# A change to a kernel

A Trainium2 kernel in Tile. Each change is traced through the code before it is run; then its result is given, and at the end why.

## The inputs

From the reference program:

~~~python
kernel_name = 'mk_macaron_d1_jaxref_r4_6a38c8'
~~~

The reference program's inputs, by name, type and shape:

~~~text
L0_attn_resid: float32 [2, 1024, 1024]
L0_attn_Wq: float32 [1024, 1024]
L0_attn_Wk: float32 [1024, 256]
L0_attn_Wv: float32 [1024, 256]
L0_attn_Wo: float32 [1024, 1024]
L0_ffn_gate_w: float32 [8, 1024]
L0_ffn_base_w: float32 [1024, 1024]
L0_ffn_base_b: float32 [1024]
L0_ffn_lora_A: float32 [8, 16, 1024]
L0_ffn_lora_B: float32 [8, 1024, 16]
~~~

## The kernel

This version passes the check below.

~~~python
from collections import deque
from contextlib import ExitStack
import concourse.bass as bass
import concourse.tile as tile
from concourse import mybir
from concourse.masks import make_identity
from concourse._compat import with_exitstack
FP = mybir.dt.float32
HP = mybir.dt.float16
I32 = mybir.dt.int32
AF = mybir.ActivationFunctionType
ALU = mybir.AluOpType
AX = mybir.AxisListType
B, T, D = 2, 1024, 1024
NH, NKV, DH, GRP = 32, 8, 32, 4
E, R = 8, 16
P = 128
KB = D // P
NT = B * T // P
TPB = T // P
EPS = 1e-5
XS = 1024.0
MROW = 32768.0
NEG = 57344.0
LATE = TPB
ATT = [t for t in range(NT) if t != LATE] + [LATE]
LOOK = [6, 6, 4, 4, 3, 3, 3, 3]
BATCH = 4
SKEW = 2
AHEAD = 5
NEARLY = 3
LOFF = 2
SB, LB = 3, 2
@with_exitstack
def kernel_body(
    ctx: ExitStack,
    tc: tile.TileContext,
    x_in: bass.AP,
    wb_in: bass.AP,
    a_in: bass.AP,
    g_in: bass.AP,
    lb_in: bass.AP,
    bias_in: bass.AP,
    wq_in: bass.AP,
    wk_in: bass.AP,
    wv_in: bass.AP,
    wo_in: bass.AP,
    cos_in: bass.AP,
    sin_in: bass.AP,
    out: bass.AP,
):
    nc = tc.nc
    xf = x_in.rearrange("b t d -> (b t) d")
    of = out.rearrange("b t d -> (b t) d")
    const = ctx.enter_context(tc.tile_pool(name="const", bufs=1))
    wres = ctx.enter_context(tc.tile_pool(name="wres", bufs=1))
    small = ctx.enter_context(tc.tile_pool(name="small", bufs=SB))
    xp = ctx.enter_context(tc.tile_pool(name="xp", bufs=5))
    fpool = ctx.enter_context(tc.tile_pool(name="f32", bufs=1))
    hlp = ctx.enter_context(tc.tile_pool(name="hl", bufs=2))
    tp = ctx.enter_context(tc.tile_pool(name="tp", bufs=5))
    dram = ctx.enter_context(tc.tile_pool(name="dram", bufs=1, space=bass.MemoryType.DRAM))
    p_dense = ctx.enter_context(tc.tile_pool(name="p_dense", bufs=2, space=bass.MemoryType.PSUM))
    p_misc = ctx.enter_context(tc.tile_pool(name="p_misc", bufs=1, space=bass.MemoryType.PSUM))
    rp = ctx.enter_context(tc.tile_pool(name="rp", bufs=1))
    stat = ctx.enter_context(tc.tile_pool(name="stat", bufs=1))
    p_s1 = ctx.enter_context(tc.tile_pool(name="p_s1", bufs=2, space=bass.MemoryType.PSUM))
    p_s2 = ctx.enter_context(tc.tile_pool(name="p_s2", bufs=2, space=bass.MemoryType.PSUM))
    p_av = ctx.enter_context(tc.tile_pool(name="p_av", bufs=1, space=bass.MemoryType.PSUM))
    ident = const.tile([P, P], FP)
    make_identity(nc, ident)
    negid = const.tile([P, P], HP)
    nc.gpsimd.tensor_scalar(negid, ident, NEG, 0.0, ALU.mult, ALU.add)
    cmask = const.tile([P, P], HP)
    nc.gpsimd.memset(cmask, 0.0)
    nc.gpsimd.affine_select(
        out=cmask, in_=cmask, compare_op=ALU.is_ge, fill=-NEG, base=0,
        pattern=[[-1, P]], channel_multiplier=1,
    )
    tri = const.tile([P, E, E], FP)
    nc.gpsimd.memset(tri, 1.0)
    nc.gpsimd.affine_select(
        out=tri, in_=tri, compare_op=ALU.is_gt, fill=0.0, base=0,
        pattern=[[1, E], [-1, E]], channel_multiplier=0,
    )
    mhalf = const.tile([P, 1], FP)
    nc.gpsimd.memset(mhalf, -0.5)
    half = const.tile([P, 1], FP)
    nc.gpsimd.memset(half, 0.5)
    ones = const.tile([P, DH], FP)
    nc.gpsimd.memset(ones, 1.0)
    cosT = const.tile([P, TPB, DH // 2], FP)
    sinT = const.tile([P, TPB, DH], FP)
    bb = const.tile([P, D], FP)
    qst = [stat.tile([P, NH, P], HP, name=f"qst{j}") for j in range(2)]
    kst = stat.tile([P, NKV, P], HP)
    kts = stat.tile([P, TPB + 1, NKV, P], HP)
    vas = stat.tile([P, TPB + 2, NKV, DH], FP)
    wss = [stat.tile([P, 2, KB // 2, 512], HP, name=f"ws{j}") for j in range(3)]
    nc.gpsimd.memset(kst[:, :, 3 * DH : 3 * DH + 2], -MROW)
    nc.gpsimd.memset(kst[:, :, 3 * DH + 2 :], 0.0)
    xts, Ts = {}, {}
    pinned = [True]
    def pin(ins):
        if pinned[0]:
            tc.keep_in_program_order(ins)
    late = {}
    def load_x(t):
        xt = xp.tile([P, D], FP, name="xt")
        pin(nc.sync.dma_start(out=xt, in_=late["x"] if t == LATE and late else xf[bass.ts(t, P), :]))
        xts[t] = xt
    load_x(0)
    wb = wres.tile([P, 2, 2, KB, 512], HP)
    ag = wres.tile([P, 2, KB, P + E], HP)
    lbh = wres.tile([P, D], HP)
    lbl = wres.tile([P, D], HP)
    wstr = dram.tile([5, 2, P, 2, KB // 2, 512], HP)
    HK = KB // 2
    S, INV = {}, {}
    stream = deque()
    stage_ctx = ExitStack()
    stg = stage_ctx.enter_context(tc.tile_pool(name="stg", bufs=1))
    junk = stg.tile([P, 1, HK, 512], HP, name="junk").to_broadcast([P, 2, HK, 512])
    def piece(slot, srcs, h, eng):
        if slot < 0:
            st = wss[slot].rearrange("p a k n -> p (a k n)").bitcast(FP)
            st = st.rearrange("p (k n) -> p k n", n=512)
        elif slot >= 3:
            st = (qst + [kts[:, HK : 2 * HK]])[slot - 3]
            st = st.rearrange("p k h c -> p (k h c)" if slot == 5 else "p h c -> p (h c)")
            st = st.bitcast(FP).rearrange("p (k n) -> p k n", n=512)
        else:
            st = stg.tile([P, HK, 512], FP, name=f"st{slot}")
        c = 0
        for src in srcs:
            n = src.shape[1]
            ins = eng.dma_start(
                out=st[:, :, c : c + n],
                in_=src[h * (D // 2) : (h + 1) * (D // 2), :].rearrange("(k p) n -> p k n", p=P),
            )
            pin(ins)
            c += n
        return st
    def squares(aps, junk):
        am = small.tile([P, 2], FP, name="am")
        for j, (ap, jk) in enumerate(zip(aps, junk)):
            nc.scalar.activation(jk, ap, AF.Square, accum_out=am[:, j : j + 1])
        return am
    def pow2(am, name, least=None):
        sq = small.tile([P, 1], FP, name="sq")
        nc.vector.tensor_tensor(sq, am[:, 0:1], am[:, 1:2], ALU.add)
        nc.vector.tensor_scalar(sq, sq, 2.0**-120, 2.0**120, ALU.max, ALU.min)
        every = p_s2.tile([P, GRP, P], FP, name="s2")[:, 0, :]
        nc.tensor.matmul(every, lhsT=sq.to_broadcast([P, P]), rhs=ident, start=True, stop=True)
        ar = small.tile([P, 1], FP, name="ar")
        nc.vector.tensor_reduce(ar, every, AX.X, ALU.max)
        nc.gpsimd.tensor_tensor(ar, ar, half, ALU.pow)
        e = small.tile([P, 1], FP, name="e")
        nc.vector.tensor_scalar(e.bitcast(I32), ar.bitcast(I32), 0x7F800000, None, ALU.bitwise_and)
        if least is not None:
            nc.vector.tensor_tensor(e, e, least, ALU.max)
        tag = "_".join(map(str, name))
        s = const.tile([P, 1], FP, name="s_" + tag)
        nc.vector.reciprocal(s, e)
        nc.vector.tensor_scalar(s, s, 16384.0, None, ALU.mult)
        inv = const.tile([P, 1], FP, name="i_" + tag)
        nc.gpsimd.tensor_scalar(inv, e, 1.0 / 16384.0, 0.0, ALU.mult, ALU.add)
        S[name], INV[name] = s, inv
    marks = {}
    def split(hi, lo, src, s, k):
        if k % 4 == 3:
            nc.gpsimd.tensor_scalar(hi, src, s, 0.0, ALU.mult, ALU.add)
        else:
            nc.scalar.activation(hi, src, AF.Copy, scale=s)
        nc.vector.scalar_tensor_tensor(lo, src, s, hi, ALU.mult, ALU.subtract)
    def base_squares(n, sts):
        return squares(sts, [wb[:, n, 0, h * HK : (h + 1) * HK, :] for h in range(2)])
    def prep_base(n, sts, am):
        least = const.tile([P, 1], FP, name=f"lb{n}")
        if n == 0:
            nc.vector.scalar_tensor_tensor(least, INV["a",], 2.0**32, INV["l",], ALU.mult, ALU.mult)
        else:
            nc.vector.tensor_scalar(least, INV["b", 0], 16384.0, None, ALU.mult)
        pow2(am, ("b", n), least)
        if n == 0:
            inva2 = const.tile([P, 1], FP)
            nc.vector.scalar_tensor_tensor(inva2, INV["a",], 2.0, INV["l",], ALU.mult, ALU.mult)
            nc.vector.tensor_tensor(inva2, inva2, S["b", 0], ALU.mult)
            S["inva2"] = inva2
        for k in range(KB):
            split(wb[:, n, 0, k, :], wb[:, n, 1, k, :], sts[k // HK][:, k % HK, :], S["b", n], k)
        u = const.tile([P, 1], FP, name=f"uf{n}")
        nc.gpsimd.tensor_scalar(u, INV["b", n], 0.5 / XS, 0.0, ALU.mult, ALU.add)
        S["uf", n] = u
    def prep_gate(sts):
        pow2(squares(sts, [ag[:, 0, h * HK : (h + 1) * HK, :] for h in range(2)]), ("a",))
        for h in range(2):
            k = slice(h * HK, (h + 1) * HK)
            split(ag[:, 0, k], ag[:, 1, k], sts[h], S["a",], 0)
        cg = const.tile([P, 1], FP)
        nc.gpsimd.tensor_scalar(cg, INV["a",], 1.0 / XS, 0.0, ALU.mult, ALU.add)
        S["cg"] = cg
    def prep_lora(st):
        c = const.tile([P, 2], FP, name="sl")
        nc.vector.tensor_copy(c[:, 0:1], S["l",])
        nc.vector.scalar_tensor_tensor(c[:, 1:2], INV["b", 0], S["l",], S["b", 1], ALU.mult, ALU.mult)
        for n in range(2):
            h, s = bass.ts(n, 512), c[:, n : n + 1]
            nc.scalar.activation(lbh[:, h], st[:, h], AF.Copy, scale=s)
            nc.vector.scalar_tensor_tensor(lbl[:, h], st[:, h], s, lbh[:, h], ALU.mult, ALU.subtract)
        nc.scalar.mul(bb, bb, 0.5)
    KV = [wk_in, wv_in]
    CHUNKS = {
        2: (KV, [(("k",), 0, 256), (("v",), 256, 512)]),
        0: ([wq_in[:, 0:512]], [(("q", 0), 0, 512)]),
        1: ([wq_in[:, 512:1024]], [(("q", 1), 0, 512)]),
        3: ([wo_in[:, 0:512]], [(("o", 0), 0, 512)]),
        4: ([wo_in[:, 512:1024]], [(("o", 1), 0, 512)]),
    }
    staged, written = {}, set()
    def stage(ci, h, slot, eng):
        staged[ci, h] = piece(slot, CHUNKS[ci][0], h, eng)
    kth = kts[:, 0:HK].rearrange("p k h c -> p (k h c)")
    kth = kth.rearrange("p (a k n) -> p a k n", a=2, n=512)
    vah = vas[:, 2:].rearrange("p t g d -> p (t g d)").bitcast(HP)
    vah = vah.rearrange("p (a k n) -> p a k n", a=2, n=512)
    outs = wss + [kth, vah]
    sums = {}
    def stream_squares(ci):
        if (ci, 0) not in staged or (ci, 1) not in staged or ci in sums:
            return
        sts = [staged[ci, h] for h in range(2)]
        sums[ci] = [
            squares([st[:, :, c0:c1] for st in sts], [junk[:, j, :, 0 : c1 - c0] for j in range(2)])
            for _, c0, c1 in CHUNKS[ci][1]
        ]
    def prep_stream(ci, slots, after, keep, nxt):
        parts = CHUNKS[ci][1]
        stream_squares(ci)
        sts = [staged.pop((ci, h)) for h in range(2)]
        yield
        yield
        for (name, c0, c1), am in zip(parts, sums.pop(ci)):
            pow2(am, name)
        yield
        for h in range(2):
            sp = outs[slots[h]]
            for k in range(HK):
                for name, c0, c1 in parts:
                    split(sp[:, 0, k, c0:c1], sp[:, 1, k, c0:c1], sts[h][:, k, c0:c1], S[name], k)
                if k == 1 and nxt is not None:
                    stream_squares(nxt)
                yield
            nc.scalar.dma_start(out=wstr[ci, h], in_=sp)
            if keep:
                stream.append((ci, sp))
            if after[h]:
                stage(*after[h], nc.sync)
            yield True
    def prep_rest():
        yield from prep_stream(2, (0, 1), [(1, 0, 0), (1, 1, 1)], True, 3)
        yield from prep_stream(3, (4, 3), [(4, 0, 2), (4, 1, 5)], False, 0)
        yield from prep_stream(0, (2, 0), [None, None], True, 1)
        for j in range(2):
            nc.gpsimd.memset(qst[j][:, :, 3 * DH :], 0.0)
        yield from prep_stream(1, (1, 2), [None, None], True, 4)
        yield from prep_stream(4, (0, 1), [None, None], False, None)
    def scales():
        for n in range(2):
            c = const.tile([P, 1], FP, name=f"cs{n}")
            nc.vector.scalar_tensor_tensor(
                c, INV["q", n], 2.0**26 / (DH**0.5), INV["k",], ALU.mult, ALU.mult
            )
            S["cs", n] = c
            u = const.tile([P, 1], FP, name=f"uo{n}")
            nc.vector.scalar_tensor_tensor(
                u, INV["v",], 1024.0, INV["o", n], ALU.mult, ALU.mult
            )
            S["uo", n] = u
    class Split:
        def __init__(self, n):
            self.hl = hlp.tile([P, 2 * D], HP, name="hl")
            self.tt = tp.tile([P, 2 * KB, P], HP, name="tt")
            self.n, self.done = n, 0
        def add(self, src, act=False):
            w, i = D // self.n, self.done
            src = src[:, i * w : (i + 1) * w]
            hi = self.hl[:, 2 * i * w : (2 * i + 1) * w]
            if act:
                nc.scalar.copy(hi, src)
            else:
                nc.gpsimd.tensor_scalar(hi, src, 1.0, 0.0, ALU.mult, ALU.add)
            nc.vector.tensor_tensor(self.hl[:, (2 * i + 1) * w : (2 * i + 2) * w], src, hi, ALU.subtract)
            m = 2 * KB // self.n
            pin(
                nc.sync.dma_start_transpose(
                    out=self.tt[:, i * m : (i + 1) * m, :], in_=self.hl[:, 2 * i * w : (2 * i + 2) * w]
                )
            )
            self.done += 1
        def high(self, k):
            m = KB // self.n
            return self.tt[:, k // m * 2 * m + k % m, :]
        def low(self, k):
            m = KB // self.n
            return self.tt[:, k // m * 2 * m + m + k % m, :]
    def layernorm(xt, act=False, n=1):
        st = small.tile([P, 2, 6], FP, name="bst")
        for c in range(2):
            nc.vector.bn_stats(st[:, c, :], xt[:, bass.ts(c, 512)])
        mv = small.tile([P, 2], FP, name="mv")
        nc.vector.bn_aggr(mv, st.rearrange("p a b -> p (a b)"))
        ve = small.tile([P, 1], FP, name="ve")
        nc.gpsimd.tensor_scalar(ve, mv[:, 1:2], EPS, None, ALU.add)
        r = small.tile([P, 1], FP, name="r")
        nc.gpsimd.tensor_tensor(r, ve, mhalf, ALU.pow)
        n1 = small.tile([P, 1], FP, name="n1")
        nc.vector.scalar_tensor_tensor(n1, ve, r, r, ALU.mult, ALU.mult)
        nc.vector.tensor_scalar(n1, n1, -0.5 * XS, 1.5 * XS, ALU.mult, ALU.add)
        rs = small.tile([P, 1], FP, name="rs")
        nc.vector.tensor_tensor(rs, n1, r, ALU.mult)
        nb = small.tile([P, 1], FP, name="nb")
        nc.vector.scalar_tensor_tensor(nb, mv[:, 0:1], -1.0, rs, ALU.mult, ALU.mult)
        xn = fpool.tile([P, D], FP, name="xn")
        sp = Split(n)
        for i in range(n):
            c = bass.ts(i, D // n)
            marks["xn"] = nc.scalar.activation(xn[:, c], xt[:, c], AF.Identity, bias=nb, scale=rs)
            sp.add(xn, act)
        return sp
    def dense(ps, tt, wsel, n=512, last=True):
        for k in range(KB):
            wh, wl = wsel(k)
            th, tl = tt.high(k), tt.low(k)
            nc.tensor.matmul(ps, lhsT=th, rhs=wh, start=(k == 0), stop=False)
            nc.tensor.matmul(ps, lhsT=th, rhs=wl, start=False, stop=False)
            nc.tensor.matmul(ps, lhsT=tl, rhs=wh, start=False, stop=(last and k == KB - 1))
            if k % 2 == 1:
                yield
    turn = [2]
    def prefetch(ci):
        for h in range(2):
            w = wss[turn[0] % 3]
            turn[0] += 1
            nc.sync.dma_start(out=w, in_=wstr[ci, h])
            stream.append((ci, w))
    order = deque()
    def dense_streamed(ps, tt, ci):
        halves = []
        for h in range(2):
            c, w = stream.popleft()
            assert c == ci
            halves.append(w)
        def wsel(k):
            w = halves[k // (KB // 2)]
            return w[:, 0, k % (KB // 2), :], w[:, 1, k % (KB // 2), :]
        yield from dense(ps, tt, wsel)
        if order:
            prefetch(order.popleft())
    def ffn(xt, tt, done):
        psa = p_misc.tile([P, 512], FP, name="misc")
        yield from dense(psa[:, 0 : P + E], tt, lambda k: (ag[:, 0, k, :], ag[:, 1, k, :]))
        for n in range(2):
            c = bass.ts(n, 512)
            nc.gpsimd.tensor_tensor(xt[:, c], xt[:, c], bb[:, c], ALU.add)
        lg = small.tile([P, E], FP, name="lg")
        nc.scalar.activation(lg, psa[:, P : P + E], AF.Copy, scale=S["cg"])
        nv = small.tile([P, 1], FP, name="nv")
        nc.vector.tensor_reduce(nv, lg, AX.X, ALU.max, negate=True)
        ex = small.tile([P, E], FP, name="ex")
        nc.scalar.activation(ex, lg, AF.Exp, bias=nv)
        fe = lg.unsqueeze(1).to_broadcast([P, E, E])
        ee = lg.unsqueeze(2).to_broadcast([P, E, E])
        lw = small.tile([P, E, R], FP, name="lw", bufs=1)
        gt, eq = lw[:, :, 0:E], lw[:, :, E : 2 * E]
        nc.vector.tensor_tensor(gt, fe, ee, ALU.is_gt)
        nc.vector.tensor_tensor(eq, fe, ee, ALU.is_equal)
        nc.vector.tensor_tensor(eq, eq, tri, ALU.mult)
        nc.vector.tensor_tensor(gt, gt, eq, ALU.add)
        rk = small.tile([P, E], FP, name="rk")
        nc.vector.tensor_reduce(rk, gt, AX.X, ALU.add)
        nc.vector.scalar_tensor_tensor(ex, rk, 1.5, ex, ALU.is_lt, ALU.mult)
        sm = small.tile([P, 1], FP, name="sm")
        nc.vector.tensor_reduce(sm, ex, AX.X, ALU.add)
        nc.vector.reciprocal(sm, sm)
        nc.vector.tensor_scalar(ex, ex, sm, S["inva2"], ALU.mult, ALU.mult)
        nc.vector.tensor_tensor(
            lw, psa[:, 0:P].rearrange("p (e r) -> p e r", r=R),
            ex.unsqueeze(2).to_broadcast([P, E, R]), ALU.mult,
        )
        yield True
        psb = [None, None]
        lh = ll = None
        for n in range(2):
            ps = p_dense.tile([P, 512], FP, name="pd")
            psb[n] = ps
            yield from dense(
                ps, tt, lambda k: (wb[:, n, 0, k, :], wb[:, n, 1, k, :]), last=False
            )
            if n == 0:
                pst = p_misc.tile([P, 512], FP, name="misc")
                nc.tensor.transpose(pst[:, 0:P], lw.rearrange("p e r -> p (e r)"), ident)
                lh = small.tile([P, P], HP, name="lh", bufs=LB)
                ll = small.tile([P, P], HP, name="ll", bufs=LB)
                nc.scalar.copy(lh, pst[:, 0:P])
                nc.vector.tensor_tensor(ll, pst[:, 0:P], lh, ALU.subtract)
                yield
            c = bass.ts(n, 512)
            nc.tensor.matmul(ps, lhsT=lh, rhs=lbh[:, c], start=False, stop=False)
            nc.tensor.matmul(ps, lhsT=lh, rhs=lbl[:, c], start=False, stop=False)
            nc.tensor.matmul(ps, lhsT=ll, rhs=lbh[:, c], start=False, stop=True)
            nc.vector.scalar_tensor_tensor(xt[:, c], ps, S["uf", n], xt[:, c], ALU.mult, ALU.add)
            done(n)
            if n == 0:
                yield True
    def stage_a1(t):
        tt = layernorm(xts[t], t < 2)
        yield
        def done(n):
            if n == 1:
                Ts["x2", t] = layernorm(xts[t])
                if t == LATE:
                    late["x"] = dram.tile([P, D], FP, name="xlate")
                    nc.sync.dma_start(out=late["x"], in_=xts.pop(t))
        yield from ffn(xts[t], tt, done)
        yield True
    def rope(ps, n, nh, i):
        qs = rp.tile([P, 16, DH], FP, name="qs")[:, 0:nh, :]
        nc.scalar.activation(qs, ps.rearrange("p (h d) -> p h d", d=DH), AF.Copy, scale=2.0**-23)
        t1 = rp.tile([P, 16, DH], FP, name="t1")[:, 0:nh, :]
        t2 = rp.tile([P, 16, DH], FP, name="t2")[:, 0:nh, :]
        H = DH // 2
        nc.vector.tensor_tensor(
            t1.rearrange("p h (a d) -> p (h a) d", a=2),
            qs.rearrange("p h (a d) -> p (h a) d", a=2),
            cosT[:, i, :].unsqueeze(1).to_broadcast([P, 2 * nh, H]), ALU.mult,
        )
        nc.gpsimd.tensor_tensor(
            t2[:, :, 0:H], qs[:, :, H:DH],
            sinT[:, i, 0:H].unsqueeze(1).to_broadcast([P, nh, H]), ALU.mult,
        )
        nc.gpsimd.tensor_tensor(
            t2[:, :, H:DH], qs[:, :, 0:H],
            sinT[:, i, H:DH].unsqueeze(1).to_broadcast([P, nh, H]), ALU.mult,
        )
        nc.vector.tensor_tensor(t1, t1, t2, ALU.add)
        return t1
    KT, VA, QS, CTX, CT = {}, {}, {}, {}, {}
    def kv_out(t, ps):
        i = t % TPB
        k1 = rope(ps[:, 0:256], 256, NKV, i)
        va = vas[:, t % (TPB + 2)]
        nc.scalar.activation(
            va, ps[:, 256:512].rearrange("p (g d) -> p g d", d=DH), AF.Copy, scale=2.0**-20
        )
        VA[t] = va
        ks = kst
        nc.scalar.copy(ks[:, :, 0:DH], k1)
        nc.vector.tensor_tensor(ks[:, :, DH : 2 * DH], k1, ks[:, :, 0:DH], ALU.subtract)
        nc.vector.tensor_copy(ks[:, :, 2 * DH : 3 * DH], ks[:, :, 0:DH])
        kt = kts[:, (t + TPB) % (TPB + 1)]
        nc.sync.dma_start_transpose(out=kt, in_=ks.rearrange("p g c -> p (g c)"))
        KT[t] = kt
    def q_out(t, n, ps):
        qs = QS[t] = qst[t % 2]
        q1 = rope(ps, 512, 16, t % TPB)
        h = slice(n * 16, n * 16 + 16)
        nc.scalar.copy(qs[:, h, 0:DH], q1)
        nc.vector.tensor_tensor(qs[:, h, 2 * DH : 3 * DH], q1, qs[:, h, 0:DH], ALU.subtract)
        nc.vector.tensor_copy(qs[:, h, DH : 2 * DH], qs[:, h, 0:DH])
        ready[t] = n + 1
        if t == LATE and n == 1:
            late["q"] = dram.tile([P, NH, P], HP, name="qlate")
            nc.sync.dma_start(out=late["q"], in_=qs)
    def stage_a2(t):
        tt = Ts.pop(("x2", t))
        for ci in (2, 0, 1):
            ps = p_dense.tile([P, 512], FP, name="pd")
            yield from dense_streamed(ps, tt, ci)
            if ci == 2:
                kv_out(t, ps)
            else:
                q_out(t, ci, ps)
            yield True
    def first_a2(ts):
        tts = [Ts.pop(("x2", t)) for t in ts]
        for ci in (2, 0, 1):
            pss = [p_dense.tile([P, 512], FP, name="pd") for t in ts]
            for h in range(2):
                c, w = stream.popleft()
                assert c == ci
                for tt, ps in zip(tts, pss):
                    for k in range(HK):
                        kk = h * HK + k
                        th, tl = tt.high(kk), tt.low(kk)
                        nc.tensor.matmul(ps, lhsT=th, rhs=w[:, 0, k, :], start=(kk == 0), stop=False)
                        nc.tensor.matmul(ps, lhsT=th, rhs=w[:, 1, k, :], start=False, stop=False)
                        nc.tensor.matmul(ps, lhsT=tl, rhs=w[:, 0, k, :], start=False, stop=(kk == KB - 1))
                yield
            for t, ps in zip(ts, pss):
                if ci == 2:
                    kv_out(t, ps)
                else:
                    q_out(t, ci, ps)
    def qt_load(t, g):
        q = qtp.tile([P, GRP, P], HP, name="qt")
        nc.sync.dma_start_transpose(
            out=q, in_=QS[t][:, g * GRP : (g + 1) * GRP, :].rearrange("p h c -> p (h c)")
        )
        return q
    def unit_s1(t, g):
        b0 = t - t % TPB
        L = t - b0 + 1
        q = Ts.pop(("q1", (t, g)))
        mx = small.tile([P, TPB, GRP], FP, name="mx")
        for j in reversed(range(L)):
            ps = p_s1.tile([P, GRP, P], FP, name="s1")
            diag = j == L - 1
            off = diag and L > LOFF
            pem = diag and not off
            for h in range(GRP):
                nc.tensor.matmul(
                    ps[:, h, :], lhsT=q[0 : 3 * DH, h, :], rhs=KT[b0 + j][0 : 3 * DH, g, :],
                    start=(not pem or h == 0), stop=not pem,
                )
            if pem:
                nc.tensor.matmul(
                    ps, lhsT=negid, rhs=cmask.unsqueeze(1).to_broadcast([P, GRP, P]),
                    start=False, stop=True,
                )
            if off:
                sm = pp.tile([P, GRP, P], FP, name="sm", bufs=1)
                nc.scalar.copy(sm, ps)
                nc.gpsimd.affine_select(
                    out=sm, in_=sm, compare_op=ALU.is_ge, fill=-3.0e38, base=0,
                    pattern=[[0, GRP], [-1, P]], channel_multiplier=1,
                )
                ps = sm
            nc.vector.tensor_reduce(mx[:, j, :], ps, AX.X, ALU.max)
            yield
        if L > 1:
            m = small.tile([P, GRP], FP, name="m4")
            nc.vector.tensor_reduce(m, mx[:, 0:L, :].rearrange("p j h -> p h j"), AX.X, ALU.max)
        else:
            m = mx[:, 0, :]
        hs = slice(g * GRP, (g + 1) * GRP)
        mh = QS[t][:, hs, 3 * DH]
        ml = QS[t][:, hs, 3 * DH + 1]
        nc.vector.tensor_scalar(mh, m, 1.0 / MROW, None, ALU.mult)
        nc.vector.scalar_tensor_tensor(ml, m, 1.0 / MROW, mh, ALU.mult, ALU.subtract)
        Ts["q2", t, g] = qt_load(t, g)
    pend = deque()
    ready = {}
    avt = [None]
    class Context:
        def __init__(self):
            self.tt = tp.tile([P, 2 * KB, P], HP, name="tt")
        def high(self, k):
            return self.tt[:, k, :]
        def low(self, k):
            return self.tt[:, KB + k, :]
    def av_batch():
        t, g, L, us = pend.popleft()
        if us[0][0] == 0:
            avt[0] = p_av.tile([P, 2, P], FP, name="av")
        av = avt[0]
        prev = None
        for n, (j, p32) in enumerate(reversed(us)):
            for i, w in enumerate((VA[t - t % TPB + j][:, g, :], ones)):
                for h in range(GRP):
                    rows = slice(h * DH, (h + 1) * DH)
                    with ExitStack() as st:
                        if prev is not None:
                            st.enter_context(tc.high_priority())
                            st.enter_context(tc.issue_after(prev.ins))
                        prev = nc.tensor.matmul(
                            av[rows, i, :], lhsT=w, rhs=p32[:, h, :],
                            start=(us[0][0] == 0 and n == 0 and i == 0), stop=(us[-1][0] == L - 1 and n == len(us) - 1),
                            skip_group_check=True, tile_position=(0, h * DH),
                        )
        if us[-1][0] == L - 1:
            o = pp.tile([P, 2, P], FP, name="o", bufs=2)
            nc.scalar.copy(o, av)
            rc = pp.tile([P, P], FP, name="rc", bufs=1)
            nc.vector.reciprocal(rc, o[:, 1, :])
            if t not in CTX:
                CTX[t] = Context()
            c = CTX[t]
            o2 = pp.tile([P, P], FP, name="o2", bufs=2)
            nc.vector.tensor_tensor(o2, o[:, 0, :], rc, ALU.mult)
            nc.scalar.copy(c.high(g), o2)
            nc.gpsimd.tensor_tensor(c.low(g), o2, c.high(g), ALU.subtract)
            if g == NKV - 1:
                CT[t] = CTX.pop(t)
    def av_add(t, g, j, L, p32):
        if not pend or len(pend[-1][3]) == BATCH or pend[-1][0:2] != (t, g):
            pend.append((t, g, L, []))
        pend[-1][3].append((j, p32))
        after = 0
        while len(pend) > 1:
            after = sum(len(b[3]) for b in list(pend)[1:])
            if after < SKEW:
                break
            av_batch()
    s2_ins = []
    def behind(g, n):
        while True:
            if len(s2_ins) > n:
                with tc.issue_after(s2_ins[-1 - n]):
                    v = next(g, 0)
            else:
                v = next(g, 0)
            if v == 0:
                return
            yield v
    def unit_s2(t, g):
        b0 = t - t % TPB
        L = t - b0 + 1
        q = Ts.pop(("q2", t, g))
        cs = S["cs", g // 4]
        for j in range(L):
            ps = p_s2.tile([P, GRP, P], FP, name="s2")
            ins = nc.tensor.matmul(
                ps.rearrange("p h k -> p (h k)"), lhsT=KT[b0 + j][:, g, :],
                rhs=q.rearrange("p h k -> p (h k)"), start=True, stop=True,
            )
            s2_ins.append(ins.ins)
            p32 = pp.tile([P, GRP, P], FP, name="p32", bufs=8)
            nc.scalar.activation(p32, ps, AF.Exp, scale=cs)
            if j == L - 1:
                nc.gpsimd.affine_select(
                    out=p32, in_=p32, compare_op=ALU.is_ge, fill=0.0, base=0,
                    pattern=[[0, GRP], [1, P]], channel_multiplier=-1,
                )
            av_add(t, g, j, L, p32)
            yield
    def stage_c1(t):
        while t not in CT:
            av_batch()
        tt = CT.pop(t)
        xt = xts[t]
        for n in range(2):
            ps = p_dense.tile([P, 512], FP, name="pd")
            yield from dense_streamed(ps, tt, 3 + n)
            c = bass.ts(n, 512)
            nc.vector.scalar_tensor_tensor(xt[:, c], ps, S["uo", n], xt[:, c], ALU.mult, ALU.add)
            if n == 0:
                yield True
        Ts["x3", t] = layernorm(xt)
        yield True
    def stage_c2(t):
        xt = xts[t]
        def done(n):
            if t == LATE:
                c = bass.ts(n, 512)
                nc.sync.dma_start(out=of[bass.ts(t, P), c], in_=xt[:, c])
            elif n == 1:
                nc.sync.dma_start(out=of[bass.ts(t, P), :], in_=xt)
        yield from ffn(xt, Ts.pop(("x3", t)), done)
        xts.pop(t)
        for u in {LATE - 1: (t + 5, t + 6), NT - 5: (LATE,), LATE: ()}.get(t, (t + 5,)):
            if u < NT:
                load_x(u)
        yield True
    def roundrobin(gens):
        gens = list(gens)
        while gens:
            for g in list(gens):
                try:
                    next(g)
                    yield
                except StopIteration:
                    gens.remove(g)
    agst = wss[0].rearrange("p a k n -> p (a k n)").bitcast(FP)
    agst = agst.rearrange("p (a k n) -> p a k n", a=2, n=256)[:, :, :, 0 : P + E]
    for h in range(2):
        for src, c in ((a_in, slice(0, P)), (g_in, slice(P, P + E))):
            pin(
                nc.sync.dma_start(
                    out=agst[:, h, :, c],
                    in_=src[h * (D // 2) : (h + 1) * (D // 2), :].rearrange("(k p) n -> p k n", p=P),
                )
            )
    gst = [agst[:, h] for h in range(2)]
    lst = xp.tile([P, D], FP, name="xt")
    pin(nc.sync.dma_start(out=lst, in_=lb_in))
    b0 = [piece(h - 2, [wb_in[:, 0:512]], h, nc.sync) for h in range(2)]
    load_x(1)
    a1 = [stage_a1(t) for t in range(4)]
    next(a1[0])
    with tc.issue_after(marks["xn"].ins):
        b1 = [piece(3 + h, [wb_in[:, 512:1024]], h, nc.scalar) for h in range(2)]
        stage(2, 0, 0, nc.scalar)
        stage(2, 1, 1, nc.scalar)
    prep_gate(gst)
    am = base_squares(0, b0)
    pow2(squares([lst[:, bass.ts(h, 512)] for h in range(2)], [lbh[:, bass.ts(h, 512)] for h in range(2)]), ("l",))
    prep_base(0, b0, am)
    load_x(2)
    am = base_squares(1, b1)
    next(a1[1])
    pin(nc.sync.dma_start(out=bb, in_=bias_in.partition_broadcast(P)))
    prep_base(1, b1, am)
    prep_lora(lst)
    stage(3, 0, 2, nc.sync)
    stage(3, 1, 5, nc.sync)
    stage(0, 0, 3, nc.sync)
    stage(0, 1, 4, nc.sync)
    next(a1[2])
    pin(nc.sync.dma_start(out=cosT, in_=cos_in.rearrange("(i p) d -> p i d", p=P)))
    pin(nc.sync.dma_start(out=sinT, in_=sin_in.rearrange("(i p) d -> p i d", p=P)))
    load_x(3)
    load_x(4)
    pinned[0] = False
    pr = prep_rest()
    def chunk(g):
        for end in g:
            yield
            if end:
                return
    START = (0, 0, 0, 1, 1, 1, 2, 2, 2, "f", "f", 3, "f", 3, "f", 3, "f", "f")
    f2 = None
    for t in START:
        if t == "f":
            f2 = f2 or first_a2([0, 1])
            while not stream:
                next(pr)
            next(f2)
            continue
        for _ in chunk(a1[t]):
            if len(stream) < 3:
                next(pr, None)
    for _ in f2:
        pass
    for _ in pr:
        pass
    scales()
    stage_ctx.close()
    qtp = ctx.enter_context(tc.tile_pool(name="qt", bufs=5, reuse_waits="tile"))
    pp = ctx.enter_context(tc.tile_pool(name="pp", bufs=2, reuse_waits="tile"))
    units = [(t, g) for t in ATT for g in range(NKV)]
    gens = {}
    def flush(_):
        while pend:
            av_batch()
        yield True
    STAGES = {"a1": stage_a1, "a2": stage_a2, "c1": stage_c1, "c2": stage_c2, "av": flush}
    SIZE = {"a1": 5.3, "a2": 5, "c1": 5.5, "c2": 5.3, "av": 0}
    def chunks(p):
        for key in p:
            if key not in gens:
                gens[key] = STAGES[key[0]](key[1])
            for end in gens[key]:
                yield
                if end:
                    break
    NORMAL = "c2 c2 c2 a2 c1 a2 a1 c1 a2 a1 a1"
    SEQS = {
        2: "a2 c2 c2 c2 c1 c1 a2 a2",
        LATE: "c2 c2 c2 av a1 a2 a1 c1 a2 c1 a2 a1",
        LATE + 1: "c2 c2 a2 a2 a1 a1 a1 a2 c2",
        LATE + 2: "a2 c1 a2 a1 c1 a2 a1 a1",
        NT - 2: "c2 c2 a2 c1 a2 c1 a2",
        NT - 1: "c2- c2 c1 c2 c1 c2",
    }
    def plan(s):
        if s == 0:
            return [("a1", 4)] * 3
        if s == NT:
            return (
                [("c2", NT - 2)] * 2 + [("av", s)] + [("c1", NT - 1)] * 2
                + [("c2", NT - 2)] * 1 + [("c1", LATE)] * 2
                + [("c2", NT - 1)] * 3 + [("c2", LATE)] * 3
            )
        tile = {
            "a2": s + 1 if 2 <= s + 1 < NT else None,
            "a1": s + 2 if 5 <= s + 2 < NT else None,
            "c1": s - 1 if s - 1 != LATE else None,
            "c2": s - 2 if s >= 2 else None,
            "c2-": s - 3,
            "c2+": s - 1,
            "av": s,
        }
        return [(k[:2], tile[k]) for k in SEQS.get(s, NORMAL).split() if tile[k] is not None]
    plans = [plan(s) for s in range(NT + 1)]
    for p in plans:
        left = {}
        for k, t in p:
            if k in ("a2", "c1"):
                order.append(left.setdefault((k, t), [2, 0, 1] if k == "a2" else [3, 4]).pop(0))
    def qt1(u):
        if u < len(units):
            Ts["q1", units[u]] = qt_load(*units[u])
    maxima = [0]
    def look(u):
        while maxima[0] < min(u, len(units)):
            v = maxima[0]
            maxima[0] += 1
            if v + 1 < u or u % (LATE * NKV):
                qt1(v + 1)
            yield from unit_s1(*units[v])
    def step(s):
        p = plans[s]
        for k, t in p:
            if k == "a1" and t in xts and (k, t) not in gens:
                gens[k, t] = stage_a1(t)
                next(gens[k, t])
        npieces = sum(SIZE[k] for k, _ in p)
        dn = behind(chunks(p), 3 * AHEAD if s < NEARLY else AHEAD)
        if s == LATE:
            t = ATT[s]
            while ready.get(t, 0) < 1:
                next(dn)
            u = s * NKV
            qt1(u)
            for _ in look(u + LOOK[t % TPB]):
                next(dn, None)
                next(dn, None)
            for _ in dn:
                pass
            return
        t = s if s < NT else LATE
        pos = ATT.index(t) * NKV
        if s == NT:
            npieces = 8
        nslots = (t % TPB + 1) * NKV
        done = 0
        slot = 0
        for g in range(NKV):
            u = pos + g + 1 + LOOK[t % TPB]
            if s == LATE - 1:
                u = min(u, LATE * NKV)
            if s == NT - 1 and g == 3:
                QS[LATE] = qst[LATE % 2]
                nc.sync.dma_start(out=QS[LATE], in_=late["q"])
            if u < len(units) and units[u][0] != t and s < NT - 1:
                while s != LATE - 1 and ready.get(units[u][0], 0) < (1 if units[u][1] < 4 else 2):
                    next(dn)
                    done += 1
            s1 = look(u)
            for _ in unit_s2(t, g):
                next(s1, None)
                slot += 1
                while done < npieces * slot / nslots:
                    next(dn, None)
                    done += 1
            for _ in s1:
                pass
        for _ in dn:
            pass
    prefetch(order.popleft())
    qt1(0)
    for _ in look(LOOK[0]):
        pass
    for s in range(NT + 1):
        step(s)
_OUTS = [((2, 1024, 1024), "float32")]
def _rope_tables():
    import math
    import numpy as np
    f = np.float32
    idx = np.arange(0, DH, 2, dtype=f) / f(DH)
    freq = f(1.0 / (2.0 * math.pi)) * np.power(f(500000.0), -idx, dtype=f)
    factor, lo, hi, l0 = 32.0, 1.0, 4.0, 2048
    scaled = np.where(freq < f(lo / l0), freq / f(factor), freq)
    smooth = np.clip((f(l0) * freq - f(lo)) / f(hi - lo), f(0.0), f(1.0))
    mid = (f(1.0) - smooth) * (freq / f(factor)) + smooth * freq
    freq = np.where((freq >= f(lo / l0)) & (freq <= f(hi / l0)), mid, scaled)
    phase = (f(2.0 * math.pi) * np.arange(T, dtype=f))[:, None] * freq[None, :]
    cos, sin = np.cos(phase), np.sin(phase)
    return (
        np.ascontiguousarray(cos.astype(f)),
        np.ascontiguousarray(np.concatenate([-sin, sin], axis=-1).astype(f)),
    )
def kernel(**inputs):
    import numpy as _np
    import concourse.bacc as _bacc
    import concourse.tile as _tile
    from concourse import mybir as _mybir
    from concourse.bass_utils import run_bass_kernel_spmd as _run
    cos, sin = _rope_tables()
    lay = {
        "x": inputs["L0_attn_resid"],
        "wb": inputs["L0_ffn_base_w"].T,
        "la": inputs["L0_ffn_lora_A"].reshape(E * R, D).T,
        "gw": inputs["L0_ffn_gate_w"].T,
        "lb": inputs["L0_ffn_lora_B"].transpose(0, 2, 1).reshape(E * R, D),
        "bias": inputs["L0_ffn_base_b"],
        "wq": inputs["L0_attn_Wq"],
        "wk": inputs["L0_attn_Wk"],
        "wv": inputs["L0_attn_Wv"],
        "wo": inputs["L0_attn_Wo"],
        "cos": cos,
        "sin": sin,
    }
    nc = _bacc.Bacc("TRN2", target_bir_lowering=False, num_devices=1)
    arrays, args = {}, []
    for name, a in lay.items():
        a = _np.ascontiguousarray(a)
        arrays[f"in_{name}_dram"] = a
        args.append(nc.dram_tensor(f"in_{name}_dram", a.shape, _mybir.dt.from_np(a.dtype), kind="ExternalInput").ap())
    for i, (shape, dtype) in enumerate(_OUTS):
        dt = _mybir.dt.from_np(_np.dtype(dtype))
        args.append(nc.dram_tensor(f"out_{i}_dram", shape, dt, kind="ExternalOutput").ap())
    with _tile.TileContext(nc, schedule_with_timeline_sim=True) as tc:
        kernel_body(tc, *args)
    r = _run(nc, [arrays], core_ids=[0])
    got = tuple(r.results[0][f"out_{i}_dram"] for i in range(len(_OUTS)))
    return got[0]
~~~

## The check

Each version is built for the chip and then run in the instruction-level simulator with its race detector on. The run must end, and the outputs must be finite and agree with the reference within bounds. A version can fail by a data race, a semaphore race, a deadlock, NaN or inf, wrong values, a read of memory that it has not written, or a refusal by the build. The simulator fills memory that was never written with NaN and refuses most reads of bytes that still belong to an earlier tile. Tile gives a tile its slot at its first write; tiles of one tag take their slots in the order in which the code first writes them, while other ready work may be reordered; a deadlock over slots is found when the kernel is built.

## Change 1, to the kernel above

~~~diff
--- before.py
+++ after.py
@@ -208,7 +208,6 @@
             h, s = bass.ts(n, 512), c[:, n : n + 1]
             nc.scalar.activation(lbh[:, h], st[:, h], AF.Copy, scale=s)
             nc.vector.scalar_tensor_tensor(lbl[:, h], st[:, h], s, lbh[:, h], ALU.mult, ALU.subtract)
-        nc.scalar.mul(bb, bb, 0.5)
     KV = [wk_in, wv_in]
     CHUNKS = {
         2: (KV, [(("k",), 0, 256), (("v",), 256, 512)]),
@@ -671,6 +670,11 @@
                     yield
                 except StopIteration:
                     gens.remove(g)
+    def chunk(g):
+        for end in g:
+            yield
+            if end:
+                return
     agst = wss[0].rearrange("p a k n -> p (a k n)").bitcast(FP)
     agst = agst.rearrange("p (a k n) -> p a k n", a=2, n=256)[:, :, :, 0 : P + E]
     for h in range(2):
@@ -697,9 +701,12 @@
     pow2(squares([lst[:, bass.ts(h, 512)] for h in range(2)], [lbh[:, bass.ts(h, 512)] for h in range(2)]), ("l",))
     prep_base(0, b0, am)
     load_x(2)
+    pin(nc.sync.dma_start(out=bb, in_=bias_in.partition_broadcast(P)))
+    nc.scalar.mul(bb, bb, 0.5)
+    for _ in chunk(a1[0]):
+        pass
     am = base_squares(1, b1)
     next(a1[1])
-    pin(nc.sync.dma_start(out=bb, in_=bias_in.partition_broadcast(P)))
     prep_base(1, b1, am)
     prep_lora(lst)
     stage(3, 0, 2, nc.sync)
@@ -713,12 +720,7 @@
     load_x(4)
     pinned[0] = False
     pr = prep_rest()
-    def chunk(g):
-        for end in g:
-            yield
-            if end:
-                return
-    START = (0, 0, 0, 1, 1, 1, 2, 2, 2, "f", "f", 3, "f", 3, "f", 3, "f", "f")
+    START = (0, 0, 1, 1, 1, 2, 2, 2, "f", "f", 3, "f", 3, "f", 3, "f", "f")
     f2 = None
     for t in START:
         if t == "f":
~~~

### Trace

1. The diff, hunk by hunk.
 - `prep_lora` loses `nc.scalar.mul(bb, bb, 0.5)`; touches `bb` (const, [128,1024] fp32).
 - `chunk` is defined before `agst`, same body.
 - After `load_x(2)`: the `bb` DMA (pinned, sync), `nc.scalar.mul(bb, bb, 0.5)`, then `for _ in chunk(a1[0])`. The old `bb` DMA after `next(a1[1])` goes.
 - The later `chunk` definition goes and `START` loses its first 0. Touched: tags `misc`, `lg`, `nv`, `ex`, `lw`, `rk`, `sm`, buffer `xts[0]`, and the pacing of `prep_rest`.

2. What runs early? `next(a1[0])` already ran `layernorm` and stopped at the bare `yield`. The new `chunk(a1[0])` enters `ffn`: the gate dense gives 4 yields (k=1,3,5,7), then the routing code ends in `yield True`. `chunk` yields once more and returns when resumed. The generator stops before `psb`, so `wb[:,1]`, `lbh` and `S["uf", 1]` are not read.

3. Is every operand produced by then? `ag` and `S["cg"]` come from `prep_gate(gst)`. `S["inva2"]` comes from `prep_base(0, b0, am)`, whose `INV["l",]` comes from the preceding `pow2`. `tri` and `ident` are set at the top. The transposed input is the `tt` from `next(a1[0])`. All precede the new loop.

4. Is `bb` right? DMA write, scalar halving, then gpsimd `tensor_tensor(xt[:, c], xt[:, c], bb[:, c], ALU.add)`. All use the same tile, so RAW edges are recorded in that order. The multiply exists once, so no double or missing halving. The GpSimd add has SBUF operands only. Closed.

5. Does the add spoil `xts[0]` for layernorm? `bn_stats` and the `xn` activation were traced earlier, so the add carries a WAR edge to them.

6. Three chunks of a1[0] exist: gate; n=0 with `yield True`; n=1 followed by stage_a1's `yield True`. One runs early and two zeros remain in `START`, so `x2` of tile 0 exists before `first_a2([0, 1])`. The new tuple still holds three 1s, three 2s, six "f" and three 3s.

7. Slots. `misc` has one buffer: `psa` is last read by the `lw` multiply inside the early chunk; the next `misc` is `pst` in the next chunk. `lw` has one buffer: tile 0's is read by the transpose in that next chunk, before a1[1] writes its own. Nothing between (`base_squares`, `pow2`, `prep_lora`) takes either tag. `pow2` uses `s2`, `sq`, `ar`, `e`, none held by a1[0]. `xt` order stays x0, lst, x1, x2, x3, x4 over 5 buffers; x4 follows `prep_lora(lst)`. `hl` and `tt` first writes keep their order. No cycle.

8. Pinned order on sync: x2, then `bb`, then a1[1]'s transpose. `bb` has no earlier reader, so its DMA waits on nothing that comes later.

9. Pacing: does `prep_rest` fall short? Each `prep_stream` gives 3 + 2*(4+1) = 13 yields. The stream reaches three entries at 13+13+3+5 = 34 calls. Formerly a1[0..2] offered 5+6+5 = 16 each, 48; now 11+16+16 = 43. 43 exceeds 34, so the same gate `if len(stream) < 3` stops it at the same point before the first "f". From there the sequence is unchanged.

10. Could an overlapping buffer still be hit? At that point `wss[0]`, `wss[1]` and `wss[2]` hold (2,0), (2,1) and (0,0). `wss[0]` is rewritten for (0,1) only after "f" popped and read it. `kth` and `vah` are stored by `wstr[3, h]` DMAs at calls 18 to 26, before `kv_out` writes `kts[:, 0]` for t=1. `qst` staging for chunk 0 is read before `q_out`, since that follows the pop of (0,1). `assert c == ci` sees 2,2,0,0,1,1.

11. tile 0's chunk now interleaves differently with `prep_base(1)`: `ag`, `psa` and `xts[0]` are disjoint from `wb[:, 1]`, `qst` and the `s2` bank. The Trainium skill's PSUM page warns of same-bank access by two engines; `misc` and `s2` are different pools, and live tiles never share a bank. Reads of `psa` by scalar and vector on one tile are serialized by the tile tracking.

12. Names: `chunk` is defined before its first call, and no later code rebinds it before the `START` loop.

13. Forecast: no fault found. The riskiest new access is the GpSimd read of `bb` for tile 0, closed by the DMA and `nc.scalar.mul(bb, bb, 0.5)` placed just before the loop. Second is the pacing, closed by 43 against 34. The version is expected to pass; the remaining risk is a scheduler-dependent build problem.

Verdict before the run: it passes the check (chance of passing: 92 in 100).

### Result

The version passed the check.

## Why change 1 passed

A near version read memory that it had not written, or went out of bounds:

~~~text
RuntimeError: Attempt to read data for sbuf tensor bb_122 (id: 15) accessed memory that's uninitialized
~~~

From that version to this one:

~~~diff
--- before.py
+++ after.py
@@ -209,5 +209,4 @@
             nc.scalar.activation(lbh[:, h], st[:, h], AF.Copy, scale=s)
             nc.vector.scalar_tensor_tensor(lbl[:, h], st[:, h], s, lbh[:, h], ALU.mult, ALU.subtract)
-        nc.scalar.mul(bb, bb, 0.5)
     KV = [wk_in, wv_in]
     CHUNKS = {
@@ -703,9 +702,10 @@
     prep_base(0, b0, am)
     load_x(2)
+    pin(nc.sync.dma_start(out=bb, in_=bias_in.partition_broadcast(P)))
+    nc.scalar.mul(bb, bb, 0.5)
     for _ in chunk(a1[0]):
         pass
     am = base_squares(1, b1)
     next(a1[1])
-    pin(nc.sync.dma_start(out=bb, in_=bias_in.partition_broadcast(P)))
     prep_base(1, b1, am)
     prep_lora(lst)
~~~

`ffn` adds the bias in place: `nc.gpsimd.tensor_tensor(xt[:, c], xt[:, c], bb[:, c], ALU.add)`. Running one chunk of `a1[0]` before `prep_base(1, b1, am)` moves the first such add ahead of the place where `bb` used to be loaded and halved. The change keeps it right by placing `pin(nc.sync.dma_start(out=bb, ...))` and `nc.scalar.mul(bb, bb, 0.5)` directly before `for _ in chunk(a1[0])`. The load, halving and add are therefore traced in that order, and dependencies on the tile follow it.

The near version has the early chunk but leaves the load after `next(a1[1])` and the halving in `prep_lora`. No write to `bb` precedes its first read in the traced code, so no dependency can hold that read back. The message names `bb_122` as uninitialized; the reader is likely tile 0's GpSimd add. Moving only the load would have left tile 0 with an unhalved bias (not run).

The rule comes from the code and the message: a read is ordered only behind writes already traced. The rest of the early chunk needs `ag`, `S["cg"]` and `S["inva2"]`, all made by `prep_gate` and `prep_base(0, b0, am)`. It stops before `wb[:, 1]`, `lbh` or `S["uf", 1]` is read.

On a chip. No chip run of this version is shown, and a pass in the simulator leaves that open.

The trace in hindsight. The forecast was right. Step 4 decided it, with step 3 for the other operands and step 13 naming the same access as riskiest.

Step 10 has one false detail: "stored by `wstr[3, h]` DMAs at calls 18 to 26". `prep_stream(3, ...)` starts at call 14, splits first in call 17, and issues its two stores in calls 21 and 26. Both are before call 34, so the conclusion stands.

Recounted and correct: 13 yields per stream, the third stream entry at call 34, 16 offers per tile, 48 before against 43 now, six "f" in `START`. The pass settles the doubts about slots and pacing for the simulator.

To carry over. When a generator that emits instructions is advanced earlier, list every tile its new portion reads and check that each load and each in-place scaling is traced before that point, not merely somewhere in the setup.
